# Rescheduling of the softplus chain, decay exponentials, y-sum matmuls and a few TensorE and ScalarE jobs in the scan pipeline

A Trainium2 kernel in raw Bass, reviewed for correctness before it was run.

## The reference

~~~python
import numpy as np
import jax
import jax.numpy as jnp
def _softmax(x, axis=-1):
    return jax.nn.softmax(x, axis=axis)
def _gelu(x):
    return jax.nn.gelu(x, approximate=True)
def _silu(x):
    return jax.nn.silu(x)
def _sigmoid(x):
    return jax.nn.sigmoid(x)
def _layernorm(x, axis=-1, eps=1e-05):
    m = jnp.mean(x, axis=axis, keepdims=True)
    v = jnp.var(x, axis=axis, keepdims=True)
    return (x - m) / jnp.sqrt(v + eps)
def _scatter_add(tgt, idx, src, axis=0):
    return tgt.at[idx].add(src)
def _segment_sum(src, seg, n):
    return jax.ops.segment_sum(src, seg, n)
kernel_name = 'mk_seq_preln_d1_jaxref_r4_bbffd6'
def setup_inputs(seed: int=0):
    np.random.seed(seed)
    _w = jnp.asarray
    def _L0_attn_setup():
        import jax, jax.numpy as jnp
        import numpy as np
        from jax import lax
        D_MODEL = 256
        N_HEADS = 4
        D_STATE = 64
        D_CONV = 4
        EXPAND = 2
        D_INNER = EXPAND * D_MODEL
        DT_RANK = 64
        H_DIN = D_INNER // N_HEADS
        H_DT = DT_RANK // N_HEADS
        H_DS = D_STATE // N_HEADS
        BATCH, SEQ = (2, 256)
        key = jax.random.key(seed)
        ks = jax.random.split(key, 8)
        hidden_states = jax.random.normal(ks[0], (BATCH, SEQ, D_MODEL), dtype=jnp.float32)
        s_in = 1.0 / np.sqrt(D_MODEL)
        in_proj_w = jax.random.uniform(ks[1], (2 * D_INNER, D_MODEL), minval=-s_in, maxval=s_in)
        s_c = 1.0 / np.sqrt(D_CONV)
        conv_w = jax.random.uniform(ks[2], (D_INNER, 1, D_CONV), minval=-s_c, maxval=s_c)
        conv_b = jax.random.uniform(ks[3], (D_INNER,), minval=-s_c, maxval=s_c)
        s_x = 1.0 / np.sqrt(H_DIN)
        x_proj_w = jax.random.uniform(ks[4], ((2 * H_DS + H_DT) * N_HEADS, H_DIN), minval=-s_x, maxval=s_x)
        s_dt = H_DT ** (-0.5)
        dt_proj_w = jax.random.uniform(ks[5], (D_INNER, H_DT), minval=-s_dt, maxval=s_dt)
        dt = jnp.exp(jax.random.uniform(ks[6], (D_INNER,)) * (np.log(0.1) - np.log(0.001)) + np.log(0.001))
        dt = jnp.clip(dt, 0.0001, None)
        dt_proj_b = dt + jnp.log(-jnp.expm1(-dt))
        A_log = jnp.log(jnp.tile(jnp.arange(1, H_DS + 1, dtype=jnp.float32), (D_INNER, 1)))
        Dskip = jnp.ones((D_INNER,), dtype=jnp.float32)
        out_proj_w = jax.random.uniform(ks[7], (D_MODEL, D_INNER), minval=-s_x, maxval=s_x)
        return {'hidden_states': hidden_states, 'in_proj_w': in_proj_w, 'conv_w': conv_w, 'conv_b': conv_b, 'x_proj_w': x_proj_w, 'dt_proj_w': dt_proj_w, 'dt_proj_b': dt_proj_b, 'A_log': A_log, 'Dskip': Dskip, 'out_proj_w': out_proj_w}
    _L0_attn_in = _L0_attn_setup()
    def _L0_ffn_setup():
        import jax, jax.numpy as jnp
        import numpy as np
        BLOCK = 16
        _GRID = jnp.array([0.0, 0.5, 1.0, 1.5, 2.0, 3.0, 4.0, 6.0], dtype=jnp.float32)
        _MID = jnp.array([0.25, 0.75, 1.25, 1.75, 2.5, 3.5, 5.0], dtype=jnp.float32)
        def fp4_quant_dequant(x):
            shape = x.shape
            xb = x.reshape(shape[:-1] + (shape[-1] // BLOCK, BLOCK))
            scale = jnp.max(jnp.abs(xb), axis=-1, keepdims=True) / 6.0
            scale = jnp.maximum(scale, jnp.float32(1e-12))
            xn = xb / scale
            idx = jnp.searchsorted(_MID, jnp.abs(xn))
            q = _GRID[idx] * jnp.sign(xn) * scale
            return q.reshape(shape)
        def fp4_linear(x, w):
            xq = fp4_quant_dequant(x)
            wq = fp4_quant_dequant(w)
            return jnp.einsum('bsk,nk->bsn', xq, wq)
        key = jax.random.key(seed)
        k1, k2, k3, k4 = jax.random.split(key, 4)
        H, I = (256, 704)
        x = jax.random.normal(k1, (4, 1024, H), dtype=jnp.float32)
        w_gate = jax.random.normal(k2, (I, H), dtype=jnp.float32) * 0.02
        w_up = jax.random.normal(k3, (I, H), dtype=jnp.float32) * 0.02
        w_down = jax.random.normal(k4, (H, I), dtype=jnp.float32) * 0.02
        return {'x': x, 'w_gate': w_gate, 'w_up': w_up, 'w_down': w_down}
    _L0_ffn_in = _L0_ffn_setup()
    _d = {'L0_attn_hidden_states': _L0_attn_in['hidden_states'], 'L0_attn_in_proj_w': _L0_attn_in['in_proj_w'], 'L0_attn_conv_w': _L0_attn_in['conv_w'], 'L0_attn_conv_b': _L0_attn_in['conv_b'], 'L0_attn_x_proj_w': _L0_attn_in['x_proj_w'], 'L0_attn_dt_proj_w': _L0_attn_in['dt_proj_w'], 'L0_attn_dt_proj_b': _L0_attn_in['dt_proj_b'], 'L0_attn_A_log': _L0_attn_in['A_log'], 'L0_attn_Dskip': _L0_attn_in['Dskip'], 'L0_attn_out_proj_w': _L0_attn_in['out_proj_w'], 'L0_ffn_w_gate': _L0_ffn_in['w_gate'], 'L0_ffn_w_up': _L0_ffn_in['w_up'], 'L0_ffn_w_down': _L0_ffn_in['w_down']}
    _x0 = _d['L0_attn_hidden_states']
    _d['L0_attn_hidden_states'] = jax.random.normal(jax.random.fold_in(jax.random.key(seed), 1), (16, 1024, 256), dtype=_x0.dtype)
    del _x0
    return _d
def reference(L0_attn_hidden_states, L0_attn_in_proj_w, L0_attn_conv_w, L0_attn_conv_b, L0_attn_x_proj_w, L0_attn_dt_proj_w, L0_attn_dt_proj_b, L0_attn_A_log, L0_attn_Dskip, L0_attn_out_proj_w, L0_ffn_w_gate, L0_ffn_w_up, L0_ffn_w_down):
    def _L0_attn_ref(hidden_states, in_proj_w, conv_w, conv_b, x_proj_w, dt_proj_w, dt_proj_b, A_log, Dskip, out_proj_w):
        import jax, jax.numpy as jnp
        import numpy as np
        from jax import lax
        D_MODEL = 256
        N_HEADS = 4
        D_STATE = 64
        D_CONV = 4
        EXPAND = 2
        D_INNER = EXPAND * D_MODEL
        DT_RANK = 64
        H_DIN = D_INNER // N_HEADS
        H_DT = DT_RANK // N_HEADS
        H_DS = D_STATE // N_HEADS
        BATCH, SEQ = (2, 256)
        b, L, _ = hidden_states.shape
        xz = hidden_states @ in_proj_w.T
        x, z = jnp.split(xz, 2, axis=-1)
        xp = jnp.pad(x, ((0, 0), (D_CONV - 1, 0), (0, 0)))
        w = conv_w[:, 0, :]
        xc = conv_b
        for k in range(D_CONV):
            xc = xc + xp[:, k:k + L, :] * w[:, k]
        x = jax.nn.silu(xc)
        xh = x.reshape(b, L, N_HEADS, H_DIN)
        xw = x_proj_w.reshape(N_HEADS, 2 * H_DS + H_DT, H_DIN)
        x_dbl = jnp.einsum('hod,blhd->blho', xw, xh)
        dt_r, Bm, Cm = jnp.split(x_dbl, [H_DT, H_DT + H_DS], axis=-1)
        dtw = dt_proj_w.reshape(N_HEADS, H_DIN, H_DT)
        delta = jnp.einsum('hdr,blhr->blhd', dtw, dt_r)
        delta = jax.nn.softplus(delta + dt_proj_b.reshape(N_HEADS, H_DIN))
        A = -jnp.exp(A_log).reshape(N_HEADS, H_DIN, H_DS)
        def step(s, inp):
            d_t, u_t, B_t, C_t = inp
            dA = jnp.exp(d_t[..., None] * A)
            s = s * dA + (d_t * u_t)[..., None] * B_t[:, :, None, :]
            y_t = jnp.einsum('bhdn,bhn->bhd', s, C_t)
            return (s, y_t)
        s0 = jnp.zeros((b, N_HEADS, H_DIN, H_DS), dtype=x.dtype)
        scan_in = (delta.transpose(1, 0, 2, 3), xh.transpose(1, 0, 2, 3), Bm.transpose(1, 0, 2, 3), Cm.transpose(1, 0, 2, 3))
        _, ys = lax.scan(step, s0, scan_in)
        y = ys.transpose(1, 0, 2, 3).reshape(b, L, D_INNER)
        y = y + x * Dskip
        y = y * jax.nn.silu(z)
        out = y @ out_proj_w.T
        return out
    def _L0_ffn_ref(x, w_gate, w_up, w_down):
        import jax, jax.numpy as jnp
        import numpy as np
        BLOCK = 16
        _GRID = jnp.array([0.0, 0.5, 1.0, 1.5, 2.0, 3.0, 4.0, 6.0], dtype=jnp.float32)
        _MID = jnp.array([0.25, 0.75, 1.25, 1.75, 2.5, 3.5, 5.0], dtype=jnp.float32)
        def fp4_quant_dequant(x):
            shape = x.shape
            xb = x.reshape(shape[:-1] + (shape[-1] // BLOCK, BLOCK))
            scale = jnp.max(jnp.abs(xb), axis=-1, keepdims=True) / 6.0
            scale = jnp.maximum(scale, jnp.float32(1e-12))
            xn = xb / scale
            idx = jnp.searchsorted(_MID, jnp.abs(xn))
            q = _GRID[idx] * jnp.sign(xn) * scale
            return q.reshape(shape)
        def fp4_linear(x, w):
            xq = fp4_quant_dequant(x)
            wq = fp4_quant_dequant(w)
            return jnp.einsum('bsk,nk->bsn', xq, wq)
        gate = fp4_linear(x, w_gate)
        y = fp4_linear(x, w_up)
        h = jax.nn.silu(gate) * y
        return fp4_linear(h, w_down)
    x = L0_attn_hidden_states
    x = x + _L0_attn_ref(_layernorm(x, axis=-1), L0_attn_in_proj_w, L0_attn_conv_w, L0_attn_conv_b, L0_attn_x_proj_w, L0_attn_dt_proj_w, L0_attn_dt_proj_b, L0_attn_A_log, L0_attn_Dskip, L0_attn_out_proj_w)
    x = x + _L0_ffn_ref(_layernorm(x, axis=-1), L0_ffn_w_gate, L0_ffn_w_up, L0_ffn_w_down)
    return x
_drawn_inputs = setup_inputs
def setup_inputs(seed=0):
    import zlib
    import numpy as np
    out = dict(_drawn_inputs(seed))
    spreads = {'L0_attn_Dskip': (1.0, 0.6)}
    factors = {'L0_attn_x_proj_w': 8.0,
     'L0_attn_dt_proj_w': 8.0,
     'L0_attn_dt_proj_b': 8.0,
     'L0_attn_A_log': 8.0}
    for name, (base, spread) in spreads.items():
        noise = np.random.default_rng([zlib.crc32(name.encode()), seed]).standard_normal(out[name].shape)
        drawn = base * np.exp(spread * noise) if base else spread * noise
        out[name] = jnp.asarray(drawn.astype(out[name].dtype))
    for name, factor in factors.items():
        out[name] = (out[name] * factor).astype(out[name].dtype)
    return out
~~~

## The kernel before

This version passed the check below.

Parts that the change does not touch are left out, as marked.

~~~python
from contextlib import ExitStack
import concourse.bass as bass
from concourse import mybir
F32 = mybir.dt.float32
BF16 = mybir.dt.bfloat16
U32 = mybir.dt.uint32
ALU = mybir.AluOpType
ACT = mybir.ActivationFunctionType
AX = mybir.AxisListType.X
P = 128
BATCH, SEQ, DM = 16, 1024, 256
HEADS, NST, RANK, TAPS = 4, 16, 16, 4
DI = HEADS * P
KM = DM // P
INNER = 704
HALF = INNER // 2
KI = -(-INNER // P)
PADI = KI * P
CH = 512
UNITS = BATCH * SEQ // CH * HEADS
TILES = BATCH * SEQ // P
STEPS = UNITS * NST
PER = SEQ // CH * HEADS
TRIP = PER * NST
BLK = 16
WROWS = 88
WCH = INNER // WROWS
EPS = 1e-5
SCALE_MIN = 1e-12
EXP_BITS = 0x7F800000
ROUNDER = 1.5 * 2.0 ** 22
TIE = 2.0 ** -24 / 1.375
RING = 4
DB_BANKS = 3
DB_BANK = [i % DB_BANKS for i in range(TRIP)]
DB_AGO = [next(d for d in range(1, TRIP) if DB_BANK[i - d] == DB_BANK[i]) for i in range(TRIP)]
PAIRED = (1, 14)
YSUM_BACK = [2, 2] + [3] * (NST - 2)
START = {"norm": 6, "pre": 2, "scan": 0, "post": -4}
COUNT = {"norm": TILES, "pre": UNITS, "scan": UNITS, "post": TILES}
LEAD, TRAIL = 8, 8
class Ix:
    def __init__(self, b, k, per):
        self.b, self.k, self.per = b, k, per
    def __add__(self, d):
        return Ix(self.b, self.k + d, self.per)
    def val(self, times=1, plus=0):
        return self.b * (self.per * times) + (self.k * times + plus)
    def mod(self, m):
        assert self.per % m == 0
        return self.k % m
    def div(self, m, times=1, plus=0):
        assert self.per % m == 0
        return self.b * (self.per // m * times) + (self.k // m * times + plus)
    def within(self, count):
        return not isinstance(self.b, int) or 0 <= self.val() < count
def wait(eng, sem, value):
# ... lines 58 to 62 left out
def build(nc, hidden, win_t, conv_w, conv_b, xw, dtw, dt_b, a_log, dskip, wo_t, w_gate, w_up, w_down,
# ... lines 64 to 66 left out
    with ExitStack() as ctx:
        def sb(name, shape, dt=F32):
            return ctx.enter_context(nc.sbuf_tensor(name, [P] + shape, dt))
        def bank(name):
            return ctx.enter_context(nc.psum_tensor(name, [P, 512], F32))
        def sem(name):
            return ctx.enter_context(nc.semaphore(name))
# ... lines 74 to 218 left out
        W_GATE, W_UP, W_DOWN = range(3)
        GU_COLS, D_COLS = WCH * DM, KM * INNER
# ... lines 221 to 224 left out
        QUANT_DVE = {32 + 4 * i: (w, k) for i, (w, k) in enumerate(
            [(w, k) for w in range(3) for k in (0, 1, 2)] + [(w, k) for w in range(3) for k in (4, 5, 6, 7, 8)])}
        QUANT_POOL = {44: (0, 3), 56: (1, 3), 68: (2, 3), 88: (0, 9), 108: (1, 9), 126: (2, 9)}
        PLACE_AFTER = {-3: W_GATE, -2: W_UP, 0: W_DOWN}
# ... lines 229 to 240 left out
        def timetable(b, j, n):
            u = Ix(b, j, PER)
            def due(job, slot):
                if n != slot % NST:
                    return None
# ... lines 246 to 253 left out
        def _(sp):
            def const(dst, src):
                sp.dma_start(dst, src).then_inc(ld_const, 16)
            def constants(j):
# ... lines 258 to 269 left out
                const(wo[:, :, :], wo_t.rearrange("(h p) n -> p h n", p=P))
            sp.dma_start(ident[:, :], ident_c).then_inc(ld_ident, 16)
            def unit(b, j):
                b = fresh(sp, b)
# ... lines 274 to 286 left out
            for s in ot_free:
                sp.wait_ge(s, 16 + 16 * TILES // 2)
        CONSTS = 11 * 16
        @block.scalar
        def _(act):
            act.preload_act_table_set("exp_and_others")
            for w, dram in ((W_GATE, w_gate), (W_UP, w_up), (W_DOWN, w_down)):
                rows = w_raw[w].shape[0]
                act.dma_start(w_raw[w].rearrange("p (c k) -> p c k", k=dram.shape[1]),
                              dram.rearrange("(c p) k -> p c k", p=rows)).then_inc(ld_weight[w], 16)
            def step(b, j, n):
                u, due = timetable(b, j, n)
                gc = Ix(b, j * NST + n + 1, TRIP)
                if gc.within(STEPS):
                    wait(act, weighted, gc.val(plus=1 - RING))
                    wait(act, c_spread, gc.val(plus=1))
                    act.activation(cs[:, gc.k % RING, :], cbank[:, :], ACT.Copy).then_inc(c_copied, 1)
                if v := due("pre", 23):
                    wait(act, sp_act, v.val(3, 1))
                    act.activation(spl[:, :], spe[:, :], ACT.Ln, bias=1.0).then_inc(sp_act, 1)
                    act.preload_act_table_set("exp_and_others")
                g = Ix(b, j * NST + n + 3, TRIP)
                if g.within(STEPS):
                    gu, gn = g.k // NST, g.k % NST
                    if gn == 0:
                        wait(act, sp_pool, Ix(b, gu, PER).val(3, 2))
                    wait(act, scanned, g.val(plus=1 - RING))
                    act.activation(decay[:, g.k % RING, :], delta[:, gu % 2, :], ACT.Exp,
                                   scale=aneg[:, gu % HEADS, gn:gn + 1]).then_inc(decayed, 1)
                if t := due("norm", 9):
                    wait(act, st1, t.val(2, 2))
                    wait(act, xn_tp, t.val())
                    act.activation(xn[:, :], xin[:, t.mod(4), :], ACT.Identity, bias=mv1[:, 0:1],
                                   scale=-1.0).then_inc(centred1, 1)
                if t := due("norm", 10):
                    wait(act, centred1, t.val(plus=1))
                    wait(act, rs1, t.val(2, 2))
                    act.activation(xn[:, :], xn[:, :], ACT.Copy, scale=ve1[:, 1:2]).then_inc(xn_done, 1)
                if t := due("post", 20):
                    wait(act, centred2, t.val(plus=1))
                    wait(act, rs2, t.val(2, 2))
                    act.activation(v2[:, :], v2[:, :], ACT.Copy, scale=ve2[:, 1:2]).then_inc(v_done, 1)
                if t := due("post", 19):
                    wait(act, st2, t.val(2, 2))
                    wait(act, v_tp, t.val())
                    act.activation(v2[:, :], x1[:, t.mod(4), :], ACT.Identity, bias=mv2[:, 0:1],
                                   scale=-1.0).then_inc(centred2, 1)
                for part, slot in ((0, 35), (1, 38)):
                    if t := due("post", slot):
                        wait(act, gu_mm, t.val(4, 2 * part + 1))
                        wait(act, h_op, t.val(4, 2 * part - 1))
                        act.activation(sg[:, :], bank_a[:, 0:HALF], ACT.Tanh, scale=0.5).then_inc(silu_g, 1)
                for part, slot in ((0, 62), (1, 64)):
                    if t := due("post", slot):
                        wait(act, h_tp, t.val(2, part + 1))
                        if part == 0:
                            wait(act, dn_mm, t.val())
                        act.activation(ht[:, 3 * part:3 * part + 3, :],
                                       bank_b[:, 0:3 * P].rearrange("p (k t) -> p k t", k=3),
                                       ACT.Copy).then_inc(ht_done, 1)
                if t := due("post", 28):
                    wait(act, v_tp, t.val(plus=1))
                    wait(act, gu_mm, t.val(4))
                    act.activation(vt[:, :, :], bank_b[:, 0:DM].rearrange("p (k t) -> p k t", k=KM),
                                   ACT.Copy).then_inc(vt_done, 1)
                if t := due("norm", 18):
                    wait(act, xn_tp, t.val(plus=1))
                    wait(act, xz_mm, t.div(4, 8, -8))
                    i = t.mod(4)
                    act.activation(xnt[:, t.mod(8) // 4, :, i * P:(i + 1) * P],
                                   bank_b[:, 0:DM].rearrange("p (k t) -> p k t", k=KM),
                                   ACT.Copy).then_inc(xnt_done, 1)
                if v := due("pre", 8):
                    wait(act, xz_mm, v.val(2, 1))
                    wait(act, tail_done, v.val(plus=1 - HEADS))
                    act.activation(xpad[:, v.mod(HEADS), TAPS - 1:], pbank[:, :], ACT.Copy).then_inc(x_evac, 1)
                    h = v.mod(HEADS)
                    wait(act, x_evac, v.val(plus=1))
                    wait(act, u_done, v.val())
                    if isinstance(b, int) and v.val() == 0:
                        act.wait_ge(zeroed, 2)
                    act.activation(acc[:, :], xpad[:, h, 0:CH], ACT.Identity, bias=cb[:, h:h + 1],
                                   scale=cw[:, h, 0:1]).then_inc(conv_op, 1)
                if v := due("pre", 11):
                    wait(act, xz_mm, v.val(2, 2))
                    wait(act, sz_done, v.val())
                    act.activation(zc[:, :], pbank[:, :], ACT.Copy).then_inc(z_act, 1)
                    wait(act, conv_op, v.val(TAPS, TAPS))
                    wait(act, u_done, v.val())
                    act.activation(sgx[:, :], acc[:, :], ACT.Tanh).then_inc(silu_x, 1)
                if v := due("pre", 12):
                    wait(act, silu_x, v.val(2, 1))
                    act.activation(sgx[:, :], sgx[:, :], ACT.Identity, bias=1.0).then_inc(silu_x, 1)
                    act.activation(tz[:, :], pbank[:, :], ACT.Tanh, scale=0.5).then_inc(z_act, 1)
                if v := due("pre", 13):
                    wait(act, z_act, v.val(3, 2))
                    act.activation(tz[:, :], tz[:, :], ACT.Identity, bias=1.0).then_inc(z_act, 1)
                if v := due("pre", 15):
                    wait(act, xd_mm, v.val(plus=1))
                    wait(act, dt_mm, v.val())
                    wait(act, res_mm, v.val(2))
                    act.activation(hi[:, :], pbank[:, :], ACT.Copy).then_inc(xd_evac, 1)
                    act.activation(xdbl[:, :], pbank[:, :], ACT.Copy).then_inc(xd_evac, 1)
                if v := due("pre", 17):
                    wait(act, res_mm, v.val(2, 1))
                    act.activation(mid[:, :], pbank[:, :], ACT.Copy).then_inc(mid_done, 1)
                if v := due("pre", 19):
                    wait(act, res_mm, v.val(2, 2))
                    wait(act, c_spread, v.val(NST, -NST))
                    act.activation(pieces[:, v.mod(2), :], pbank[:, :], ACT.Copy).then_inc(pieces_done, 1)
                if v := due("pre", 21):
                    h = v.mod(HEADS)
                    wait(act, dt_mm, v.val(plus=1))
                    wait(act, sp_pool, v.val(3))
                    wait(act, sp_corr, v.val())
                    act.activation(spx[:, :], pbank[:, :], ACT.Abs, bias=dtb[:, h:h + 1]).then_inc(dt_evac, 1)
                    act.activation(spr[:, :], pbank[:, :], ACT.Relu, bias=dtb[:, h:h + 1]).then_inc(dt_evac, 1)
                    wait(act, dt_evac, v.val(2, 1))
                    act.activation(spe[:, :], spx[:, :], ACT.Exp, scale=-1.0).then_inc(sp_act, 1)
                if v := due("pre", 22):
                    act.preload_act_table_set("natural_log")
                if v := due("pre", 23):
                    act.activation(spw[:, :], spe[:, :], ACT.Identity, bias=1.0).then_inc(sp_act, 1)
            def unit(trip, j):
                for n in range(NST):
                    step(fresh(act, trip), j, n)
            def place_weight(j):
                w = PLACE_AFTER.get(j)
                if j == -4:
                    act.wait_ge(ld_const, CONSTS)
                    act.activation(aneg[:, :, :], alog[:, :, :], ACT.Exp).then_inc(a_exp, 1)
                if j == -3:
                    act.wait_ge(a_ready, 5)
                if w == W_DOWN:
                    act.wait_ge(zeroed, 1)
                    for k in range(KI):
                        rows = min(P, INNER - k * P)
                        act.wait_ge(wt_pe, 2 * KM + k + 1)
                        act.activation(wd[0:rows, k, :], (bank_a, bank_b)[k % 2][0:rows, 0:DM],
                                       ACT.Copy).then_inc(wt_act, 1)
                elif w is not None:
                    dst, by = ((wg, -1.0), (wu, -0.5))[w]
                    for k in range(KM):
                        act.wait_ge(wt_pe, w * KM + k + 1)
                        act.activation(dst[:, k, 0:HALF], bank_a[:, 0:HALF], ACT.Copy, scale=by).then_inc(wt_act, 1)
                        act.activation(dst[:, k, HALF:INNER], bank_b[:, 0:HALF], ACT.Copy,
                                       scale=by).then_inc(wt_act, 1)
            trips(act, unit, place_weight)
        @block.gpsimd
        def _(pool):
# ... lines 437 to 450 left out
            def step(b, j, n):
                u, due = timetable(b, j, n)
                g = Ix(b, j * NST + n - 1, TRIP)
                if g.within(STEPS):
                    gn = g.k % NST
                    wait(pool, scanned, g.val(plus=1))
                    wait(pool, c_copied, g.val(plus=1))
                    wait(pool, summed, g.val(plus=1 - RING))
                    pool.tensor_tensor(prod[:, gn % RING, :], state[:, gn, :], cs[:, gn % RING, :],
                                       ALU.mult).then_inc(weighted, 1)
                    if gn in PAIRED:
                        wait(pool, weighted, g.val(plus=1))
                        pool.tensor_tensor(prod[:, gn % RING, :], prod[:, gn % RING, :], prod[:, (gn - 1) % RING, :],
                                           ALU.add).then_inc(paired, 1)
                if t := due("post", 22):
                    wait(pool, v_scale, t.val(3, 3))
# ... lines 467 to 472 left out
                if w := due("scan", 20):
                    wait(pool, y_taken, w.val(plus=1))
                    wait(pool, sz_done, w.val(plus=1))
                    wait(pool, op_mm, w.div(4, 4, -3))
                    pool.tensor_tensor(yg[:, w.mod(8) // 4, w.mod(4), :], yt[:, :], sz[:, w.mod(2), :],
                                       ALU.mult).then_inc(yg_done, 1)
                if v := due("pre", 13):
                    wait(pool, silu_x, v.val(2, 2))
                    wait(pool, y_taken, v.val(plus=-3))
                    pool.tensor_tensor(uu[:, v.mod(4), :], acc[:, :], sgx[:, :], ALU.mult).then_inc(u_done, 1)
                if v := due("pre", 23):
                    wait(pool, z_act, v.val(3, 3))
                    wait(pool, yg_done, v.val(plus=-1))
                    pool.tensor_tensor(sz[:, v.mod(2), :], zc[:, :], tz[:, :], ALU.mult).then_inc(sz_done, 1)
                if v := due("pre", 26):
                    wait(pool, sp_corr, v.val(plus=1))
                    wait(pool, sp_act, v.val(3, 3))
                    pool.tensor_tensor(spl[:, :], spl[:, :], spw[:, :], ALU.subtract).then_inc(sp_pool, 1)
                if v := due("pre", 27):
                    wait(pool, sp_pool, v.val(3, 1))
                    wait(pool, dt_evac, v.val(2, 2))
                    wait(pool, decayed, v.val(NST, -NST))
                    pool.tensor_tensor(delta[:, v.mod(2), :], spl[:, :], spr[:, :], ALU.add).then_inc(sp_pool, 1)
                if v := due("pre", 28):
                    wait(pool, sp_pool, v.val(3, 2))
                    wait(pool, db_done, v.val(NST, -NST))
                    pool.tensor_tensor(du[:, v.mod(2), :], delta[:, v.mod(2), :], uu[:, v.mod(4), :],
                                       ALU.mult).then_inc(sp_pool, 1)
                if t := due("norm", 8):
                    rstd(t, mv1, ve1, st1, rs1, xn_done)
# ... lines 503 to 514 left out
            def quantise(w, k):
                pool.wait_ge(quantised[w], k)
                s = w_scale[w]
                pool.tensor_tensor(blocks(w_raw[w]), blocks(w_raw[w]),
                                   spread(s[:, 2 if k == 3 else 1, :], s.shape[2]), ALU.mult).then_inc(quantised[w], 1)
            def unit(trip, j):
                for n in range(NST):
# ... lines 522 to 524 left out
            def free_stage(j):
                if j == 0:
                    pool.wait_ge(wt_pe, 2 * KM + KI)
            trips(pool, unit, free_stage)
        @block.vector
        def _(dve):
# ... lines 531 to 544 left out
            ROUND = (round_bits, round_magic, round_up, round_down)
# ... lines 546 to 560 left out
            def between(b, j, n, due):
# ... lines 562 to 567 left out
                if w := due("scan", 18):
                    wait(dve, summed, w.val(NST, NST))
                    wait(dve, yg_done, w.val())
                    dve.scalar_tensor_tensor(yt[:, :], uu[:, w.mod(4), :], dsk[:, w.mod(HEADS):w.mod(HEADS) + 1],
                                             ybank[:, :], ALU.mult, ALU.add).then_inc(y_taken, 1)
                if t := due("post", 36):
                    silu_gate(t, 0)
                if t := due("post", 41):
                    gated(t, 1)
                if t := due("norm", 5):
                    wait(dve, ld_x[t.mod(4)], t.div(4, 16, 16))
                    wait(dve, st1, t.val(2))
                    dve.bn_stats(stats1[:, :], xin[:, t.mod(4), :]).then_inc(st1, 1)
# ... lines 581 to 583 left out
                    wait(dve, v_done, t.val(plus=1))
                    wait(dve, v_quant, t.val())
                    block_max(v2[:, :], vs).then_inc(v_scale, 1)
                if t := due("post", 22):
                    wait(dve, v_scale, t.val(3, 2))
                    block_recip(vs).then_inc(v_scale, 1)
                for k, slot in ((0, 24), (2, 25)):
                    if t := due("post", slot):
                        wait(dve, v_norm, t.val(plus=1))
                        wait(dve, v_round, t.val(4, k))
                        ROUND[k](v2[:, :], vw[:, :]).then_inc(v_round, 1)
                if v := due("pre", 25):
                    wait(dve, sp_act, v.val(3, 3))
                    dve.scalar_tensor_tensor(spw[:, :], spw[:, :], 1.0, spe[:, :], ALU.subtract,
                                             ALU.subtract).then_inc(sp_corr, 1)
                if v := due("pre", 10):
                    conv_tap(v, 2)
                if v := due("pre", 11):
                    wait(dve, conv_op, v.val(TAPS, TAPS))
                    h = v.mod(HEADS)
                    if v.mod(PER) < HEADS:
                        dve.tensor_copy(xpad[:, h, 0:TAPS - 1], xpad[:, h, CH:]).then_inc(tail_done, 1)
                    else:
                        dve.memset(xpad[:, h, 0:TAPS - 1], 0.0).then_inc(tail_done, 1)
                if t := due("post", 43):
# ... lines 609 to 617 left out
            def h_rounding(t, k):
# ... lines 619 to 622 left out
                ROUND[k](hv[t.mod(2)], hw[:, :]).then_inc(h_round, 1)
            def silu_gate(t, part):
                wait(dve, silu_g, t.val(2, part + 1))
                wait(dve, h_tp, t.val(2, -2))
                dve.scalar_tensor_tensor(hv[t.mod(2)][:, part * HALF:(part + 1) * HALF], sg[:, :], 1.0,
                                         bank_a[:, 0:HALF], ALU.add, ALU.mult).then_inc(h_op, 1)
            def gated(t, part):
                hp = hv[t.mod(2)][:, part * HALF:(part + 1) * HALF]
                wait(dve, gu_mm, t.val(4, 2 * part + 2))
                wait(dve, h_op, t.val(4, 2 * part + 1))
                dve.tensor_tensor(hp, hp, bank_b[:, 0:HALF], ALU.mult).then_inc(h_op, 1)
            def conv_tap(v, k):
                h = v.mod(HEADS)
# ... lines 636 to 638 left out
            def behind(b, j, n, due):
                if t := due("post", 16):
                    wait(dve, op_mm, t.val(plus=1))
                    wait(dve, ld_res[t.mod(2)], t.div(2, 16, 16))
                    dve.tensor_tensor(x1[:, t.mod(4), :], bank_a[:, 0:DM], xres[:, t.mod(2), :],
                                      ALU.add).then_inc(x1_done, 1)
                if t := due("post", 77):
                    wait(dve, dn_mm, t.val(plus=1))
                    wait(dve, ot_free[t.mod(2)], t.div(2, 16, 16))
                    dve.tensor_tensor(ot[:, t.mod(2), :], bank_a[:, 0:DM], x1[:, t.mod(4), :],
                                      ALU.add).then_inc(o_done, 1)
# ... lines 650 to 669 left out
            def step(b, j, n):
# ... lines 671 to 678 left out
                if g1.within(STEPS):
                    gu, gn = g1.k // NST, g1.k % NST
                    if gn == 0:
                        wait(dve, sp_pool, Ix(b, gu, PER).val(3, 3))
                    wait(dve, b_spread, g1.val(plus=1))
                    t = db[DB_BANK[g1.k % TRIP]]
                    dve.tensor_tensor(t[:, :], t[:, :], du[:, gu % 2, :], ALU.mult).then_inc(db_done, 1)
                between(b, j, n, due)
                g = Ix(b, j * NST + n, TRIP)
                if g.within(STEPS):
                    h = u.mod(HEADS)
                    late = u.mod(PER) >= HEADS
                    wait(dve, decayed, g.val(plus=1))
                    wait(dve, db_done, g.val(plus=1))
                    wait(dve, weighted, g.val(plus=1 - NST))
                    start = carry[:, h, n:n + 1] if late else 0.0
                    dve.tensor_tensor_scan(state[:, n, :], decay[:, n % RING, :], db[DB_BANK[g.k % TRIP]][:, :], start,
                                           ALU.mult, ALU.add).then_inc(scanned, 1)
                behind(b, j, n, due)
                if n == NST - 1 and g.within(STEPS) and not late:
                    wait(dve, scanned, g.val(plus=1))
                    dve.tensor_copy(carry[:, h, :], state[:, :, CH - 1]).then_inc(carried, 1)
                    wait(dve, carried, u.div(PER, HEADS, h + 1))
            def unit(trip, j):
                for n in range(NST):
# ... lines 704 to 706 left out
            def constants(j):
                if j == -4:
                    dve.wait_ge(a_exp, 1)
                    dve.tensor_scalar(aneg[:, :, :], aneg[:, :, :], -1.0, None, ALU.mult).then_inc(a_ready, 1)
                    dve.wait_ge(ld_const, CONSTS)
                    for weight, by in ((win[:, :, :], -1.0), (cw[:, :, :], 0.5), (cb[:, :], 0.5), (wo[:, :, :], 0.5)):
                        dve.tensor_scalar(weight, weight, by, None, ALU.mult).then_inc(a_ready, 1)
                if j == -1:
                    dve.wait_ge(wt_pe, 2 * KM)
            dve.wait_ge(zeroed, 5)
            trips(dve, unit, constants)
        @block.tensor
        def _(pe):
            pe.wait_ge(ld_ident, 16)
            pe.wait_ge(zeroed, 5)
            def step(b, j, n):
                u, due = timetable(b, j, n)
                g = Ix(b, j * NST + n + 2, TRIP)
                gu, gn = g.k // NST, g.k % NST
                if g.within(STEPS):
                    if gn == 0:
                        wait(pe, pieces_done, Ix(b, gu, PER).val(plus=1))
                    wait(pe, scanned, g.val(plus=1 - DB_AGO[g.k % TRIP]))
                    pe.matmul(db[DB_BANK[g.k % TRIP]][:, :], sel[:, gn, :], pieces[:, gu % 2, :],
                              start=True, stop=True).then_inc(b_spread, 1)
                gy = Ix(b, j * NST + n - YSUM_BACK[n], TRIP)
                yn = gy.k % NST
                if n != 2 and gy.within(STEPS) and yn + 1 not in PAIRED:
                    yu = Ix(b, gy.k // NST, PER)
                    first = yn == 0 or yn == 1 and 1 in PAIRED
                    if first:
                        wait(pe, y_taken, yu.val())
                    if yn in PAIRED:
                        wait(pe, paired, yu.val(len(PAIRED), PAIRED.index(yn) + 1))
                    else:
                        wait(pe, weighted, gy.val(plus=1))
                    pe.matmul(ybank[:, :], ident[:, :], prod[:, yn % RING, :],
                              start=first, stop=(yn == NST - 1)).then_inc(summed, 2 if yn in PAIRED else 1)
                side(b, u, due)
                if g.within(STEPS):
                    wait(pe, c_copied, g.val())
                    pe.matmul(cbank[:, :], sel[:, NST + gn, :], pieces[:, gu % 2, :],
                              start=True, stop=True).then_inc(c_spread, 1)
            def side(b, u, due):
                peeled = isinstance(b, int)
                def in_proj(v, part, k):
                    h = v.mod(HEADS)
                    return pe.matmul(pbank[:, :], win[:, k, part * DI + h * P:part * DI + (h + 1) * P],
                                     xnt[:, v.mod(8) // 4, k, :], start=(k == 0), stop=(k == KM - 1))
                if v := due("pre", 6):
                    wait(pe, xnt_done, v.div(4, 4, 4))
                    wait(pe, dt_evac, v.val(2))
                    in_proj(v, 0, 0)
                if v := due("pre", 7):
                    in_proj(v, 0, 1).then_inc(xz_mm, 1)
                if v := due("pre", 9):
                    wait(pe, x_evac, v.val(plus=1))
                    in_proj(v, 1, 0)
                if v := due("pre", 10):
                    in_proj(v, 1, 1).then_inc(xz_mm, 1)
                if v := due("pre", 14):
                    wait(pe, z_act, v.val(3, 2))
                    wait(pe, u_done, v.val(plus=1))
                    pe.matmul(pbank[:, :], xws[:, v.mod(HEADS), :], uu[:, v.mod(4), :],
                              start=True, stop=True).then_inc(xd_mm, 1)
                if v := due("pre", 16):
                    wait(pe, xd_evac, v.val(2, 2))
                    pe.matmul(pbank[:, :], less[:, 0, :], hi[:, :], start=False, stop=True,
                              skip_group_check=True).then_inc(res_mm, 1)
                if v := due("pre", 18):
                    wait(pe, mid_done, v.val(plus=1))
                    pe.matmul(pbank[:, :], less[:, 1, :], mid[:, :], start=False, stop=True,
                              skip_group_check=True).then_inc(res_mm, 1)
                if v := due("pre", 20):
                    wait(pe, pieces_done, v.val(plus=1))
                    pe.matmul(pbank[:, :], dtws[:, v.mod(HEADS), :], xdbl[:, :],
                              start=True, stop=True).then_inc(dt_mm, 1)
                if t := due("norm", 17):
                    wait(pe, xn_done, t.val(plus=1))
                    wait(pe, ht_done, t.val(2, -24))
                    if peeled:
                        wait(pe, xnt_done, t.val())
                        wait(pe, vt_done, t.val(plus=-10))
                    for k in range(KM):
                        last = pe.transpose(bank_b[:, k * P:(k + 1) * P], xn[:, k * P:(k + 1) * P], ident[:, :])
                    last.then_inc(xn_tp, 1)
                for part, slot in ((0, 35), (1, 40)):
                    if t := due("post", slot):
                        if part == 1:
                            wait(pe, h_op, t.val(4, 2))
                        elif (t + 11).within(TILES):
                            wait(pe, xnt_done, t.val(plus=12))
                        else:
                            wait(pe, ht_done, t.val(2, -2))
# ... lines 801 to 804 left out
                for part, slot in ((0, 61), (1, 63)):
                    if t := due("post", slot):
                        wait(pe, h_quant, t.val(plus=1))
                        if part == 1:
                            wait(pe, ht_done, t.val(2, 1))
                        elif (t + 2).within(TILES):
                            wait(pe, vt_done, t.val(plus=3))
                        else:
                            wait(pe, h_op, 4 * TILES)
                            wait(pe, ht_done, t.val(2))
                        for k in range(3):
                            last = pe.transpose(bank_b[:, k * P:(k + 1) * P],
                                                hh[:, t.mod(2), (3 * part + k) * P:(3 * part + k + 1) * P],
                                                ident[:, :])
                        last.then_inc(h_tp, 1)
                for part, slot, ks in ((0, 33, (0,)), (0, 34, (1,)), (1, 37, (0, 1))):
                    if t := due("post", slot):
                        for k in ks:
                            if k > 0:
                                pass
                            elif part == 1:
                                wait(pe, h_op, t.val(4, 1))
                            else:
                                wait(pe, vt_done, t.val(plus=1))
                                if (t + 1).within(TILES):
                                    wait(pe, x1_done, t.val(plus=2))
                                else:
                                    wait(pe, o_done, t.val(plus=-2))
                            last = pe.matmul(bank_a[:, 0:HALF], vt[:, k, :], wg[:, k, part * HALF:(part + 1) * HALF],
                                             start=(k == 0), stop=(k == KM - 1))
                        if k == KM - 1:
# ... lines 836 to 850 left out
                if t := due("post", 27):
                    wait(pe, v_quant, t.val(plus=1))
                    if peeled and t.val() == 0:
                        pe.wait_ge(xnt_done, 11)
                    else:
                        wait(pe, h_op, t.val(4))
# ... lines 857 to 859 left out
                for slot, heads in ((14, (0,)), (15, (1, 2, 3))):
                    if t := due("post", slot):
                        i = t.mod(4)
                        if heads[0] == 0:
                            wait(pe, yg_done, t.div(4, 4, 4))
                            wait(pe, o_done, t.val(plus=-3))
                            if peeled and t.val() < 4:
                                wait(pe, x1_done, t.val())
                                wait(pe, h_op, t.val(4, -5))
                        for h in heads:
                            last = pe.matmul(bank_a[:, 0:DM], yg[:, t.mod(8) // 4, h, i * P:(i + 1) * P],
                                             wo[:, h, :], start=(h == 0), stop=(h == HEADS - 1))
                        if h == HEADS - 1:
                            last.then_inc(op_mm, 1)
            def unit(trip, j):
                for n in range(NST):
                    step(fresh(pe, trip), j, n)
            def turn_weight(j):
                w = PLACE_AFTER.get(j)
                if j == -4:
                    pe.wait_ge(ld_const, CONSTS)
                    pe.wait_ge(a_ready, 5)
                if w is None:
                    return
                raw = w_raw[w]
                pe.wait_ge(quantised[w], 10)
                pe.wait_ge(xnt_done, j + START["norm"])
                if w == W_DOWN:
                    for k in range(KI):
                        cols = min(P, INNER - k * P)
                        pe.wait_ge(wt_act, 4 * KM + max(0, k - 1))
                        for c in range(KM):
                            last = pe.transpose((bank_a, bank_b)[k % 2][0:cols, c * P:(c + 1) * P],
                                                raw[:, c * INNER + k * P:c * INNER + k * P + cols], ident[:, :])
                        last.then_inc(wt_pe, 1)
                    pe.wait_ge(wt_act, 4 * KM + KI)
                else:
                    for k in range(KM):
                        wait(pe, wt_act, 2 * (w * KM + k))
                        for c in range(WCH):
                            o = (bank_a, bank_b)[c // (WCH // 2)]
# ... lines 901 to 903 left out
                        last.then_inc(wt_pe, 1)
                    pe.wait_ge(wt_act, 2 * KM * (w + 1))
            trips(pe, unit, turn_weight)
def kernel(**inputs):
# ... lines 908 to 955 left out
    args = [nc.dram_tensor(f"in_{k}", a.shape, mybir.dt.from_np(a.dtype), kind="ExternalInput").ap()
            for k, a in arrays.items()]
    res = nc.dram_tensor("out_x", (BATCH, SEQ, DM), F32, kind="ExternalOutput").ap()
# ... lines 959 to 962 left out
~~~

## The change

The change moves work between steps of the hand-timed pipeline so that engines stall less. The softplus chain on ScalarE is spread over steps 21 to 25, and the decay exponential that would fall while the logarithm table is active is held back and issued with the next one. On TensorE the last two y-sums of a unit are issued together. The two gate matmuls of the first half are also issued together, and the x-projection matmul goes to the end of its step. The evacuation of the transposed normalised tile moves to the front of its ScalarE step.

~~~diff
--- before.py
+++ after.py
@@ -34,9 +34,9 @@
 DB_BANKS = 3
 DB_BANK = [i % DB_BANKS for i in range(TRIP)]
 DB_AGO = [next(d for d in range(1, TRIP) if DB_BANK[i - d] == DB_BANK[i]) for i in range(TRIP)]
 PAIRED = (1, 14)
-YSUM_BACK = [2, 2] + [3] * (NST - 2)
+YSUM_BACK = [(), (3, 2), (), ()] + [(3,)] * (NST - 4)
 START = {"norm": 6, "pre": 2, "scan": 0, "post": -4}
 COUNT = {"norm": TILES, "pre": UNITS, "scan": UNITS, "post": TILES}
 LEAD, TRAIL = 8, 8
 class Ix:
@@ -295,25 +295,33 @@
                 act.dma_start(w_raw[w].rearrange("p (c k) -> p c k", k=dram.shape[1]),
                               dram.rearrange("(c p) k -> p c k", p=rows)).then_inc(ld_weight[w], 16)
             def step(b, j, n):
                 u, due = timetable(b, j, n)
+                if t := due("norm", 18):
+                    wait(act, xn_tp, t.val(plus=1))
+                    wait(act, xz_mm, t.div(4, 8, -8))
+                    i = t.mod(4)
+                    act.activation(xnt[:, t.mod(8) // 4, :, i * P:(i + 1) * P],
+                                   bank_b[:, 0:DM].rearrange("p (k t) -> p k t", k=KM),
+                                   ACT.Copy).then_inc(xnt_done, 1)
                 gc = Ix(b, j * NST + n + 1, TRIP)
                 if gc.within(STEPS):
                     wait(act, weighted, gc.val(plus=1 - RING))
                     wait(act, c_spread, gc.val(plus=1))
                     act.activation(cs[:, gc.k % RING, :], cbank[:, :], ACT.Copy).then_inc(c_copied, 1)
-                if v := due("pre", 23):
+                if v := due("pre", 25):
                     wait(act, sp_act, v.val(3, 1))
                     act.activation(spl[:, :], spe[:, :], ACT.Ln, bias=1.0).then_inc(sp_act, 1)
                     act.preload_act_table_set("exp_and_others")
-                g = Ix(b, j * NST + n + 3, TRIP)
-                if g.within(STEPS):
-                    gu, gn = g.k // NST, g.k % NST
-                    if gn == 0:
-                        wait(act, sp_pool, Ix(b, gu, PER).val(3, 2))
-                    wait(act, scanned, g.val(plus=1 - RING))
-                    act.activation(decay[:, g.k % RING, :], delta[:, gu % 2, :], ACT.Exp,
-                                   scale=aneg[:, gu % HEADS, gn:gn + 1]).then_inc(decayed, 1)
+                for ahead in () if due("pre", 24) else (2, 3) if due("pre", 25) else (3,):
+                    g = Ix(b, j * NST + n + ahead, TRIP)
+                    if g.within(STEPS):
+                        gu, gn = g.k // NST, g.k % NST
+                        if gn == 0:
+                            wait(act, sp_pool, Ix(b, gu, PER).val(3, 2))
+                        wait(act, scanned, g.val(plus=1 - RING))
+                        act.activation(decay[:, g.k % RING, :], delta[:, gu % 2, :], ACT.Exp,
+                                       scale=aneg[:, gu % HEADS, gn:gn + 1]).then_inc(decayed, 1)
                 if t := due("norm", 9):
                     wait(act, st1, t.val(2, 2))
                     wait(act, xn_tp, t.val())
                     act.activation(xn[:, :], xin[:, t.mod(4), :], ACT.Identity, bias=mv1[:, 0:1],
@@ -348,15 +356,8 @@
                     wait(act, v_tp, t.val(plus=1))
                     wait(act, gu_mm, t.val(4))
                     act.activation(vt[:, :, :], bank_b[:, 0:DM].rearrange("p (k t) -> p k t", k=KM),
                                    ACT.Copy).then_inc(vt_done, 1)
-                if t := due("norm", 18):
-                    wait(act, xn_tp, t.val(plus=1))
-                    wait(act, xz_mm, t.div(4, 8, -8))
-                    i = t.mod(4)
-                    act.activation(xnt[:, t.mod(8) // 4, :, i * P:(i + 1) * P],
-                                   bank_b[:, 0:DM].rearrange("p (k t) -> p k t", k=KM),
-                                   ACT.Copy).then_inc(xnt_done, 1)
                 if v := due("pre", 8):
                     wait(act, xz_mm, v.val(2, 1))
                     wait(act, tail_done, v.val(plus=1 - HEADS))
                     act.activation(xpad[:, v.mod(HEADS), TAPS - 1:], pbank[:, :], ACT.Copy).then_inc(x_evac, 1)
@@ -400,13 +401,15 @@
                     wait(act, sp_pool, v.val(3))
                     wait(act, sp_corr, v.val())
                     act.activation(spx[:, :], pbank[:, :], ACT.Abs, bias=dtb[:, h:h + 1]).then_inc(dt_evac, 1)
                     act.activation(spr[:, :], pbank[:, :], ACT.Relu, bias=dtb[:, h:h + 1]).then_inc(dt_evac, 1)
+                if v := due("pre", 22):
                     wait(act, dt_evac, v.val(2, 1))
                     act.activation(spe[:, :], spx[:, :], ACT.Exp, scale=-1.0).then_inc(sp_act, 1)
-                if v := due("pre", 22):
+                if v := due("pre", 23):
                     act.preload_act_table_set("natural_log")
-                if v := due("pre", 23):
+                if v := due("pre", 24):
+                    wait(act, sp_act, v.val(3, 1))
                     act.activation(spw[:, :], spe[:, :], ACT.Identity, bias=1.0).then_inc(sp_act, 1)
             def unit(trip, j):
                 for n in range(NST):
                     step(fresh(act, trip), j, n)
@@ -592,9 +595,9 @@
                         wait(dve, v_norm, t.val(plus=1))
                         wait(dve, v_round, t.val(4, k))
                         ROUND[k](v2[:, :], vw[:, :]).then_inc(v_round, 1)
                 if v := due("pre", 25):
-                    wait(dve, sp_act, v.val(3, 3))
+                    wait(dve, sp_act, v.val(3, 2))
                     dve.scalar_tensor_tensor(spw[:, :], spw[:, :], 1.0, spe[:, :], ALU.subtract,
                                              ALU.subtract).then_inc(sp_corr, 1)
                 if v := due("pre", 10):
                     conv_tap(v, 2)
@@ -723,31 +726,36 @@
                 u, due = timetable(b, j, n)
                 g = Ix(b, j * NST + n + 2, TRIP)
                 gu, gn = g.k // NST, g.k % NST
                 if g.within(STEPS):
-                    if gn == 0:
-                        wait(pe, pieces_done, Ix(b, gu, PER).val(plus=1))
-                    wait(pe, scanned, g.val(plus=1 - DB_AGO[g.k % TRIP]))
-                    pe.matmul(db[DB_BANK[g.k % TRIP]][:, :], sel[:, gn, :], pieces[:, gu % 2, :],
-                              start=True, stop=True).then_inc(b_spread, 1)
-                gy = Ix(b, j * NST + n - YSUM_BACK[n], TRIP)
-                yn = gy.k % NST
-                if n != 2 and gy.within(STEPS) and yn + 1 not in PAIRED:
-                    yu = Ix(b, gy.k // NST, PER)
-                    first = yn == 0 or yn == 1 and 1 in PAIRED
-                    if first:
-                        wait(pe, y_taken, yu.val())
-                    if yn in PAIRED:
-                        wait(pe, paired, yu.val(len(PAIRED), PAIRED.index(yn) + 1))
-                    else:
-                        wait(pe, weighted, gy.val(plus=1))
-                    pe.matmul(ybank[:, :], ident[:, :], prod[:, yn % RING, :],
-                              start=first, stop=(yn == NST - 1)).then_inc(summed, 2 if yn in PAIRED else 1)
+                    spread_b(b, g)
+                for back in YSUM_BACK[n]:
+                    gy = Ix(b, j * NST + n - back, TRIP)
+                    if gy.within(STEPS) and gy.k % NST + 1 not in PAIRED:
+                        sum_up(b, gy)
                 side(b, u, due)
                 if g.within(STEPS):
                     wait(pe, c_copied, g.val())
                     pe.matmul(cbank[:, :], sel[:, NST + gn, :], pieces[:, gu % 2, :],
                               start=True, stop=True).then_inc(c_spread, 1)
+            def spread_b(b, g):
+                gu, gn = g.k // NST, g.k % NST
+                if gn == 0:
+                    wait(pe, pieces_done, Ix(b, gu, PER).val(plus=1))
+                wait(pe, scanned, g.val(plus=1 - DB_AGO[g.k % TRIP]))
+                pe.matmul(db[DB_BANK[g.k % TRIP]][:, :], sel[:, gn, :], pieces[:, gu % 2, :],
+                          start=True, stop=True).then_inc(b_spread, 1)
+            def sum_up(b, g):
+                gu, gn = Ix(b, g.k // NST, PER), g.k % NST
+                first = gn == 0 or gn == 1 and 1 in PAIRED
+                if first:
+                    wait(pe, y_taken, gu.val())
+                if gn in PAIRED:
+                    wait(pe, paired, gu.val(len(PAIRED), PAIRED.index(gn) + 1))
+                else:
+                    wait(pe, weighted, g.val(plus=1))
+                pe.matmul(ybank[:, :], ident[:, :], prod[:, gn % RING, :],
+                          start=first, stop=(gn == NST - 1)).then_inc(summed, 2 if gn in PAIRED else 1)
             def side(b, u, due):
                 peeled = isinstance(b, int)
                 def in_proj(v, part, k):
                     h = v.mod(HEADS)
@@ -763,13 +771,8 @@
                     wait(pe, x_evac, v.val(plus=1))
                     in_proj(v, 1, 0)
                 if v := due("pre", 10):
                     in_proj(v, 1, 1).then_inc(xz_mm, 1)
-                if v := due("pre", 14):
-                    wait(pe, z_act, v.val(3, 2))
-                    wait(pe, u_done, v.val(plus=1))
-                    pe.matmul(pbank[:, :], xws[:, v.mod(HEADS), :], uu[:, v.mod(4), :],
-                              start=True, stop=True).then_inc(xd_mm, 1)
                 if v := due("pre", 16):
                     wait(pe, xd_evac, v.val(2, 2))
                     pe.matmul(pbank[:, :], less[:, 0, :], hi[:, :], start=False, stop=True,
                               skip_group_check=True).then_inc(res_mm, 1)
@@ -816,9 +819,9 @@
                             last = pe.transpose(bank_b[:, k * P:(k + 1) * P],
                                                 hh[:, t.mod(2), (3 * part + k) * P:(3 * part + k + 1) * P],
                                                 ident[:, :])
                         last.then_inc(h_tp, 1)
-                for part, slot, ks in ((0, 33, (0,)), (0, 34, (1,)), (1, 37, (0, 1))):
+                for part, slot, ks in ((0, 34, (0, 1)), (1, 37, (0, 1))):
                     if t := due("post", slot):
                         for k in ks:
                             if k > 0:
                                 pass
@@ -870,8 +873,13 @@
                             last = pe.matmul(bank_a[:, 0:DM], yg[:, t.mod(8) // 4, h, i * P:(i + 1) * P],
                                              wo[:, h, :], start=(h == 0), stop=(h == HEADS - 1))
                         if h == HEADS - 1:
                             last.then_inc(op_mm, 1)
+                if v := due("pre", 14):
+                    wait(pe, z_act, v.val(3, 2))
+                    wait(pe, u_done, v.val(plus=1))
+                    pe.matmul(pbank[:, :], xws[:, v.mod(HEADS), :], uu[:, v.mod(4), :],
+                              start=True, stop=True).then_inc(xd_mm, 1)
             def unit(trip, j):
                 for n in range(NST):
                     step(fresh(pe, trip), j, n)
             def turn_weight(j):
~~~

## The check

The check is the build for the chip, then a run in the instruction-level simulator with its race detector on. The run must end, and the outputs must be finite and agree with the reference within bounds. The ways it can end:

A. it passes
B. a data race: two accesses to the same memory (SBUF, PSUM or DRAM) that nothing orders, a PSUM bank conflict among them
C. a semaphore race: a wait that different increments can meet, or an increment or clear that is not ordered with a wait and can change what the wait sees
D. deadlock or hang: instructions wait on each other for ever, whether the build finds the cycle, the simulator stops, or the run times out
E. NaN or inf turns up in an output or on the way
F. wrong values: finite, but they differ from the reference by more than the check allows
G. a read of memory that was never written or still holds another tile's data, or an access out of bounds
H. the build refuses the kernel: no space, an operand or instruction that the hardware rules do not allow, or a check of the builder such as low-precision accumulation
I. the chip stops the program with an error

## The review, before the run

**Softplus chain.** Slots 21 to 25 all have `slot // NST == 1`, so they name one unit `v`, at n = 5 to 9.
- The `sp_act` order is now Exp (3v+1, n=6), `spw` Identity (3v+2, n=8), Ln (3v+3, n=9). Only ScalarE increments it, in order.
- VectorE waits `sp_act, v.val(3, 2)`, so `spe` and `spw` are both written before `spw` is rewritten. Ln and VectorE only share reads of `spe`.
- GpSimd at 26 waits `sp_corr` v+1 and `sp_act` 3v+3, so `spl` and the corrected `spw` are complete.
- Reuse: slot 21 still waits `sp_pool, v.val(3)` and `sp_corr, v.val()` before the next unit writes `spx`, `spr`, `spe`, `spw` or `spl`. Safe.
- Cycle: VectorE at n=9 now needs the end of ScalarE step 8. That step waits for `weighted` 6, `c_spread` 10 (TensorE step 7), `xz_mm` and old counts. None of these needs VectorE step 9. Safe.

**Decay.** This deserves the least trust.
- At n=8 the loop is empty, and at n=9 it issues `ahead` 2 and 3, which are g = 16j+11 and 16j+12. None is lost or doubled, and the order of `decayed` holds.
- Both `due` tests name the same `v`, so they agree at the edges. At j=127 `v` is 128, both are None and the old pattern runs. At j=-1 the skipped g is -5, outside `STEPS`.
- The VectorE scan of step 11 needs decay 11, now from ScalarE step 9. That step waits at most `scanned` 16j+9, which is the scan of step 8. VectorE steps 9 and 10 use decays from ScalarE steps 6 and 7. No cycle.
- Ring reuse is still covered by `scanned, g.val(plus=1 - RING)` for each g.

**Tables.** `natural_log` is active from the end of step 7 to Ln in step 9. In between run only Copy and Identity (`cs`, slot 8, `spw`). The Trainium skill's page "ScalarE: Activation LUTs" says such cheap functions are in every set. Tanh falls at n = 3, 6, 11 and 12, outside that window.

**y sums.** `YSUM_BACK` has 4 + 12 = 16 entries.
- n=1 gives yn 14 then 15, and n=4 to 15 gives yn 1 to 12. Products 0 and 13 enter through their pairs, as before. Increments are 2 + 11 + 2 + 1 = 16.
- GpSimd step 2 needs `summed` 14 within the unit. That now comes from TensorE step 1 instead of step 0. The step's first sum needs `paired` from GpSimd step 15 and its second needs `weighted` 16 from GpSimd step 0. Neither needs GpSimd step 2.
- VectorE reads `ybank` at n=2 after `summed` 16(w+1). The first sum at n=4 waits `y_taken`. No bank conflict.
- The tail is covered: at j=128, n=1, gy is 2046 and 2047.

**`norm` 18 first.** It needs TensorE step 1's transposes. ScalarE step 2 already needed the end of TensorE step 1, since `cs` for gc=3 waits `c_spread` 4. `bank_b` is reused at post 35 (n=3) only after `xnt_done, t.val(plus=12)`. That is t=j-6, hence count j+6, the tile just copied.

**Gate matmuls at slot 34.** The waits on `vt_done` and `x1_done` are kept and come before k=0. After the loop k = 1, so `gu_mm` is still incremented once per part. `bank_a` was read by VectorE at n=0 (`x1_done`), and Tanh at n=3 waits `gu_mm`.

**x-projection at the end of step 14.** It now follows the out-projection, whose waits (`yg_done`, `o_done` from VectorE step 13, and for the first four tiles `x1_done` and `h_op`) do not need `xd_mm`. ScalarE reads `pbank` at n=15 after `xd_mm`, and the correction matmuls follow at n=0 and n=2. Safe.

**Helpers, shapes and numerics.** `spread_b` and `sum_up` are defined before `trips` runs and keep the same operands. Shapes, dtypes and summation order are unchanged, and there is no new buffer or unwritten read.

Chances: A 89%, B 3%, C 2%, D 3%, E 0.5%, F 1%, G 0.5%, H 0.8%, I 0.2%.

Forecast: A

## The result

The version passed the check.

## Which parts matter

Each of these was run through the same check:

- the change without its part at lines 304 to 315 (from `if v := due("pre", 23):`) of the kernel before: read memory that it had not written, or went out of bounds ("RuntimeError: Attempt to read data for sbuf tensor spw (id: 47) accessed memory that's uninitialized")

## Why

The riskiest place is the softplus chain, because `sp_act` counts instructions and cannot tell which one ran. Before the change, Ln stood early in ScalarE slot 23 and the `spw` Identity late in it, so VectorE needed `v.val(3, 3)`. Now the order is Exp at slot 22 (3v+1), Identity at slot 24 (3v+2) and Ln at slot 25 (3v+3).

VectorE's `wait(dve, sp_act, v.val(3, 2))` therefore means that both `spe` and `spw` are written. GpSimd's `wait(pool, sp_act, v.val(3, 3))`, together with `sp_corr`, covers `spl` and the corrected `spw`.

The run with lines 304 to 315 left out decides this point. It puts Ln back in slot 23, ahead of the Identity that is now in slot 24. The second increment then comes from Ln, so VectorE's wait can be met before `spw` is written. The tool's text agrees: "Attempt to read data for sbuf tensor spw (id: 47) accessed memory that's uninitialized". In later units the same slip could expose the previous unit's `spw` (not run).

The table window rests on the same reordering. `natural_log` is loaded late in step 7 and `exp_and_others` right after Ln in step 9. The decay that would fall in step 8 is skipped by `() if due("pre", 24)` and made up by `(2, 3) if due("pre", 25)`. Within a unit those are g = 16j+11 and then 16j+12, so `decayed` still counts decays in order.

The scan of step 11 needs decay 11, which ScalarE step 9 issues. Its ring wait there asks at most for `scanned` 16j+9, the scan of VectorE step 8. If `ahead` 2 were dropped, then in the first unit decay 12 would supply the twelfth increment. Scan 11 would then read the ring slot that holds decay 7 (not run).

The y sums keep their total. Step 1 issues products 14 and 15, and steps 4 to 15 issue 1 to 12. The increments are 2 + 11 + 2 + 1 = 16, which is what VectorE's `wait(dve, summed, w.val(NST, NST))` asks for.

GpSimd step 2 needs `summed` 14 of the previous unit, which now arrives in TensorE step 1. That step needs `paired` from GpSimd step 15 and `weighted` from GpSimd step 0. Both stand before GpSimd step 2, so these waits close no cycle.

The other moves keep their waits.
- The `xnt` copy at slot 18 still waits for `xn_tp`, and it moves ahead of a `cs` copy and a decay exponential that do not depend on it.
- The gate matmuls at slot 34 keep the `vt_done` and `x1_done` waits before k=0.
- The x-projection still follows `z_act` and `u_done`. ScalarE reads its result from `pbank` only after `xd_mm`.

The full run shows that all these places hold together. The one run with a part left out takes out the Ln move and the decay loop together, and it fails in the softplus part. No run isolates the decay pattern, the y sums, the gate matmuls or the two job moves.

## On a chip

Nothing shown says whether the simulator follows the active activation table, so the pass does not settle whether that table holds the right function at each moment on a chip. The Trainium skill's page "ScalarE: Activation LUTs" says that a function missing from the active set gives wrong results without a fault, and that a compiler pass normally puts a load before each activation that needs one. Whether the new order saves time was not part of the check, and nothing shown settles it.

## The review in hindsight

The forecast of A was right. The step that the run with a part left out bears on was the first one: listing the `sp_act` order as Exp, Identity, Ln, and reading VectorE's `v.val(3, 2)` against that order. The run with a part left out fails exactly where that order is undone, on `spw`.

The review gave its lowest trust to the decay exponentials. The counts it worked out there (g = 16j+11 and 16j+12, none lost or doubled) agree with the pass, but no run tests that loop alone. The run that was made points to the softplus count as a tight coupling: the lowered wait value is right only while Ln stands behind the Identity in the count. The old value `v.val(3, 3)` would still cover `spe` and `spw` (not run). The review treated that as a routine check and did not say what would follow if Ln stayed in its old slot. This is a matter of ranking, not an error in the argument.

## What to carry to other kernels

When instructions that share a counting semaphore are reordered, list the new order of increments and reread every wait value as "which writes are now done". A wait lowered by one is right only if every write it guards is among the increments that the lower count covers. Here, with Ln and the decay loop left as they were, the lowered wait led to a read of unwritten memory. When a job is moved out of a table window, also count that each skipped item is issued once later and in order.
